# A change to a kernel

A Trainium2 kernel in Tile. Each change is traced through the code before it is run; then its result is given, and at the end why.

## The reference

~~~python
import numpy as np
import jax
import jax.numpy as jnp
def _softmax(x, axis=-1):
    return jax.nn.softmax(x, axis=axis)
def _gelu(x):
    return jax.nn.gelu(x, approximate=True)
def _silu(x):
    return jax.nn.silu(x)
def _sigmoid(x):
    return jax.nn.sigmoid(x)
def _layernorm(x, axis=-1, eps=1e-05):
    m = jnp.mean(x, axis=axis, keepdims=True)
    v = jnp.var(x, axis=axis, keepdims=True)
    return (x - m) / jnp.sqrt(v + eps)
def _scatter_add(tgt, idx, src, axis=0):
    return tgt.at[idx].add(src)
def _segment_sum(src, seg, n):
    return jax.ops.segment_sum(src, seg, n)
kernel_name = 'mk_prb_d1_jaxref_r4_eb16c9'
def setup_inputs(seed: int=0):
    np.random.seed(seed)
    _w = jnp.asarray
    def _L0_attn_setup():
        import jax, jax.numpy as jnp
        import numpy as np
        D_MODEL = 256
        STATE_DIM = 64
        BATCH = 4
        SEQ_LEN = 1024
        key = jax.random.key(seed)
        k_u, k_B, k_C = jax.random.split(key, 3)
        u = jax.random.normal(k_u, (BATCH, SEQ_LEN, D_MODEL), dtype=jnp.float32)
        log_lambda = jnp.linspace(2.94, 4.6, STATE_DIM, dtype=jnp.float32)
        B_w = jax.random.normal(k_B, (STATE_DIM, D_MODEL), dtype=jnp.float32) / np.sqrt(D_MODEL)
        C_w = jax.random.normal(k_C, (D_MODEL, STATE_DIM), dtype=jnp.float32) / np.sqrt(STATE_DIM)
        D = jnp.ones((D_MODEL,), dtype=jnp.float32)
        return {'u': u, 'log_lambda': log_lambda, 'B_w': B_w, 'C_w': C_w, 'D': D}
    _L0_attn_in = _L0_attn_setup()
    def _L0_ffn_setup():
        import jax, jax.numpy as jnp
        import numpy as np
        B, S, D, E, F = (4, 512, 256, 8, 1024)
        MIN_CAPACITY = 4
        def _make_waff():
            g = D // E
            scale = E / D
            w = np.zeros((E, D), np.float32)
            for i in range(E):
                w[i, i * g:(i + 1) * g] = scale
            return jnp.asarray(w)
        key = jax.random.key(seed)
        ks = jax.random.split(key, 6)
        inputs = jax.random.normal(ks[0], (B, S, D), dtype=jnp.float32)
        W1 = jax.random.normal(ks[1], (E, D, F), dtype=jnp.float32) * (1.0 / np.sqrt(D))
        b1 = jnp.zeros((E, F), dtype=jnp.float32)
        W2 = jax.random.normal(ks[2], (E, F, D), dtype=jnp.float32) * (1.0 / np.sqrt(F))
        b2 = jnp.zeros((E, D), dtype=jnp.float32)
        return {'inputs': inputs, 'waff': _make_waff(), 'W1': W1, 'b1': b1, 'W2': W2, 'b2': b2, 'affinity_threshold': jnp.float32(0.5)}
    _L0_ffn_in = _L0_ffn_setup()
    _d = {'L0_attn_u': _L0_attn_in['u'], 'L0_attn_log_lambda': _L0_attn_in['log_lambda'], 'L0_attn_B_w': _L0_attn_in['B_w'], 'L0_attn_C_w': _L0_attn_in['C_w'], 'L0_attn_D': _L0_attn_in['D'], 'L0_ffn_waff': _L0_ffn_in['waff'], 'L0_ffn_W1': _L0_ffn_in['W1'], 'L0_ffn_b1': _L0_ffn_in['b1'], 'L0_ffn_W2': _L0_ffn_in['W2'], 'L0_ffn_b2': _L0_ffn_in['b2'], 'L0_ffn_affinity_threshold': _L0_ffn_in['affinity_threshold']}
    _x0 = _d['L0_attn_u']
    _d['L0_attn_u'] = jax.random.normal(jax.random.fold_in(jax.random.key(seed), 1), (16, 512, 256), dtype=_x0.dtype)
    del _x0
    return _d
def reference(L0_attn_u, L0_attn_log_lambda, L0_attn_B_w, L0_attn_C_w, L0_attn_D, L0_ffn_waff, L0_ffn_W1, L0_ffn_b1, L0_ffn_W2, L0_ffn_b2, L0_ffn_affinity_threshold):
    def _L0_attn_ref(u, log_lambda, B_w, C_w, D):
        import jax, jax.numpy as jnp
        import numpy as np
        D_MODEL = 256
        STATE_DIM = 64
        BATCH = 4
        SEQ_LEN = 1024
        batch, seq_len, d = u.shape
        Bu = jnp.einsum('bld,nd->bln', u, B_w)
        lam = jax.nn.sigmoid(log_lambda)
        t = jnp.arange(seq_len, dtype=lam.dtype)
        kernel = lam[None, :] ** t[:, None]
        fft_len = 1
        while fft_len < 2 * seq_len:
            fft_len *= 2
        K_hat = jnp.fft.rfft(kernel, n=fft_len, axis=0)
        Bu_hat = jnp.fft.rfft(Bu, n=fft_len, axis=1)
        h_hat = K_hat[None, :, :] * Bu_hat
        h = jnp.fft.irfft(h_hat, n=fft_len, axis=1)[:, :seq_len, :]
        y = jnp.einsum('bln,dn->bld', h, C_w) + D * u
        return y
    def _L0_ffn_ref(inputs, waff, W1, b1, W2, b2, affinity_threshold):
        import jax, jax.numpy as jnp
        import numpy as np
        B, S, D, E, F = (4, 512, 256, 8, 1024)
        MIN_CAPACITY = 4
        def _make_waff():
            g = D // E
            scale = E / D
            w = np.zeros((E, D), np.float32)
            for i in range(E):
                w[i, i * g:(i + 1) * g] = scale
            return jnp.asarray(w)
        num = jnp.einsum('bsd,ed->bse', inputs, waff)
        x_norm = jnp.linalg.norm(inputs, axis=-1, keepdims=True)
        w_norm = jnp.linalg.norm(waff, axis=-1)
        aff = num / (x_norm * w_norm[None, None, :] + 1e-09)
        router_probs = jax.nn.softmax(aff, axis=-1)
        cap = jnp.floor(S * jax.nn.sigmoid(aff.mean() - affinity_threshold)).astype(jnp.int32)
        cap = jnp.minimum(jnp.maximum(cap, MIN_CAPACITY), S)
        tcr = jax.nn.one_hot(jnp.argmax(router_probs, axis=-1), E, dtype=inputs.dtype)
        order = jnp.argsort(-aff, axis=1)
        ranks = jnp.argsort(order, axis=1)
        ecr = (ranks < cap).astype(inputs.dtype)
        dispatch = tcr * ecr
        masks = jnp.moveaxis(dispatch, -1, 0)
        def body(acc, expert):
            W1e, b1e, W2e, b2e, me = expert
            xi = inputs * me[..., None]
            h = jax.nn.gelu(xi @ W1e + b1e, approximate=False)
            return (acc + (h @ W2e + b2e), None)
        out, _ = jax.lax.scan(body, jnp.zeros_like(inputs), (W1, b1, W2, b2, masks))
        return out
    x = L0_attn_u
    xn = _layernorm(x, axis=-1)
    x = x + _L0_attn_ref(xn, L0_attn_log_lambda, L0_attn_B_w, L0_attn_C_w, L0_attn_D) + _L0_ffn_ref(xn, L0_ffn_waff, L0_ffn_W1, L0_ffn_b1, L0_ffn_W2, L0_ffn_b2, L0_ffn_affinity_threshold)
    return x
_drawn_inputs = setup_inputs
def setup_inputs(seed=0):
    import zlib
    import numpy as np
    out = dict(_drawn_inputs(seed))
    spreads = {'L0_attn_D': (1.0, 0.2), 'L0_ffn_b1': (0.0, 0.302), 'L0_ffn_b2': (0.0, 0.1)}
    factors = {}
    for name, (base, spread) in spreads.items():
        noise = np.random.default_rng([zlib.crc32(name.encode()), seed]).standard_normal(out[name].shape)
        drawn = base * np.exp(spread * noise) if base else spread * noise
        out[name] = jnp.asarray(drawn.astype(out[name].dtype))
    for name, factor in factors.items():
        out[name] = (out[name] * factor).astype(out[name].dtype)
    return out
~~~

## The kernel

This version passes the check below. Parts that the changes do not touch are left out, as marked.

~~~python
from contextlib import ExitStack
import concourse.bass as bass
import concourse.tile as tile
from concourse import mybir
from concourse._compat import with_exitstack
from concourse.masks import make_identity
F32 = mybir.dt.float32
BF16 = mybir.dt.bfloat16
I32 = mybir.dt.int32
AF = mybir.ActivationFunctionType
ALU = mybir.AluOpType
AX = mybir.AxisListType
P = 128
B, S, D = 16, 512, 256
NS = 64
NE = 8
NF = 1024
NC = S // P
NT = B * NC
NTOK = B * S
ND = D // P
NFC = NF // P
HB = B // 2
HT = NT // 2
HTOK = NTOK // 2
PAIR = 2 * P
NP1 = 9
NP2 = (NTOK - NP1 * PAIR) // PAIR
NSING = NE
NG2 = NP2 + NSING
NHI1 = 2 * NP1
NHI2 = 2 * NP2 + NSING
WROW = ND * NF + NFC * D + NFC
NST = 4
ROW = NST + D
FAR = 16384.0
BIG = 8192.0
LN_EPS = 1e-5
# ... lines 39 to 57 left out
):
    nc = tc.nc
    PSUM = bass.MemoryType.PSUM
    dram = ctx.enter_context(tc.tile_pool(name="dram", bufs=1, space=bass.MemoryType.DRAM))
    row_d = dram.tile([NTOK, ROW], F32, name="row_d")
    z_d = dram.tile([NE, D], F32, name="z_d")
    x_rows = x.rearrange("b s d -> (b s) d")
    const = ctx.enter_context(tc.tile_pool(name="const", bufs=1))
    wpool = ctx.enter_context(tc.tile_pool(name="wpool", bufs=3))
    xsp = ctx.enter_context(tc.tile_pool(name="xs", bufs=3))
    hid = ctx.enter_context(tc.tile_pool(name="hid", bufs=2))
    held = ctx.enter_context(tc.tile_pool(name="held", bufs=NP1))
    ps_x = ctx.enter_context(tc.tile_pool(name="ps_x", bufs=1, space=PSUM))
    ps_h = ctx.enter_context(tc.tile_pool(name="ps_h", bufs=2, space=PSUM))
    ps_o = ctx.enter_context(tc.tile_pool(name="ps_o", bufs=1, space=PSUM))
    front_pools = ExitStack()
    fcon = front_pools.enter_context(tc.tile_pool(name="fcon", bufs=1))
    ident = const.tile([P, P], F32, name="ident")
    make_identity(nc, ident)
    ones = const.tile([P, P], F32, name="ones")
# ... lines 78 to 84 left out
    b2_sb = const.tile([NE, D], F32, name="b2_sb")
# ... lines 86 to 94 left out
    def iota(pattern, name, mult=0, base=0, dt=F32):
# ... lines 96 to 103 left out
    lam_all = fcon.tile([P, S], F32, name="lam_all")
# ... lines 105 to 109 left out
    with tc.tile_pool(name="ps_w", bufs=1, space=PSUM) as ps_w:
        pw = ps_w.tile([P, 2, NS + NE], F32, name="pw")
        for dc in range(ND):
            nc.tensor.matmul(out=pw[:, 0, :], lhsT=ones, rhs=wcat[:, dc, :], start=(dc == 0), stop=(dc == ND - 1))
        nc.vector.tensor_scalar(wmean, pw[:, 0, :], -1.0 / D, None, ALU.mult)
        for dc in range(ND):
            nc.vector.tensor_add(wide[:, 0, dc, 0 : NS + NE], wcat[:, dc, :], wmean)
            nc.vector.tensor_add(wide[:, 1, dc, NS : 2 * NS], wcat[:, dc, :NS], wmean[:, :NS])
            nc.vector.tensor_add(wide[:, 1, dc, 0:NE], wcat[:, dc, NS:], wmean[:, NS:])
        wsq = fcon.tile([P, ND, NE], F32, name="wsq")
        nc.vector.tensor_mul(wsq, wcat[:, :, NS:], wcat[:, :, NS:])
        for dc in range(ND):
            nc.tensor.matmul(out=pw[:, 1, :NE], lhsT=ones, rhs=wsq[:, dc, :], start=(dc == 0), stop=(dc == ND - 1))
        wss = const.tile([P, NE], F32, name="wss")
        nc.vector.tensor_copy(wss, pw[:, 1, :NE])
        wr = const.tile([P, NE], F32, name="wr")
        nc.scalar.activation(wn, wss, AF.Sqrt)
        nc.vector.tensor_scalar_max(wr, wn, 1e-30)
        nc.vector.reciprocal(wr, wr)
# ... lines 129 to 140 stand in the diff
    iota_hi = iota([[1, NHI2]], "iota_hi", dt=BF16)
    ones_b = const.tile([P, P], BF16, name="ones_b")
    nc.vector.tensor_copy(ones_b, ones)
    tri = const.tile([P, P], BF16, name="tri")
    nc.gpsimd.affine_select(
        out=tri, in_=ones_b, compare_op=ALU.is_gt, fill=0.0, base=0, pattern=[[1, P]], channel_multiplier=-1
    )
    vals = const.tile([P, 2, HT, 2], BF16, name="vals")
    u_i = iota([[1, NC]], "u_i", mult=NC, dt=I32)
    v_i = iota([[0, 1]], "v_i", mult=1, dt=I32)
    v_t = iota([[HB * 2, 2], [0, NC], [2, HB]], "v_t", base=1)
    v_f = const.tile([P, 1], F32, name="v_f")
# ... lines 153 to 156 left out
    for hf in range(2):
        nc.vector.tensor_copy(vals5[:, hf, :, :, 0], u_i.unsqueeze(2).to_broadcast([P, NC, HB]))
        nc.vector.tensor_scalar(vals5[:, hf, :, :, 1], v_t[:, hf, :, :], v_f, None, ALU.add)
    mvr = const.tile([P, B, NC, NST], F32, name="mvr")
    nc.gpsimd.memset(mvr, 0.0)
    numr = const.tile([P, S], F32, name="numr")
    aff = const.tile([P, 2, NC, HB, NE], F32, name="aff")
    disp = const.tile([P, 2, HT, NE], BF16, name="disp")
    rank = const.tile([P, 2, NE, HT], F32, name="rank")
    lo1 = const.tile([P, NT, P], BF16, name="lo1")
    pt1 = const.tile([P, HT, 2, NHI1], BF16, name="pt1")
    lo = const.tile([P, 2, HT], F32, name="lo")
    n1 = const.tile([P, NE], F32, name="n1")
    p1 = const.tile([P, NE], F32, name="p1")
    inv1 = const.tile([P, NHI1], I32, name="inv1")
    inv1n = const.tile([P, NHI1], I32, name="inv1n")
    inv_g = const.tile([P, NHI2], I32, name="inv_g")
    inv_s = const.tile([P, NHI2], I32, name="inv_s")
    gei1 = const.tile([P, NP1], I32, name="gei1")
    gei2 = const.tile([P, NG2], I32, name="gei2")
# ... lines 177 to 195 stand in the diff
            for dc in range(ND):
# ... lines 197 to 258 stand in the diff
            py = [ps_y.tile([P, 2, D], F32, name=f"py{h}") for h in range(2)]
            for k in range(2):
                c = 2 * c2 + k
                for h in range(2):
                    rows = slice(h * NS, (h + 1) * NS)
                    nc.tensor.matmul(
                        out=py[h][:, k, :], lhsT=hTc[rows, c, :], rhs=cw_sb[rows, :], start=True, stop=True
                    )
            for h in range(2):
                nc.scalar.copy(rows_out[h][:, 2 * c2 : 2 * c2 + 2, NST:], py[h])
        for h in range(2):
            b = 2 * q + h
            nc.scalar.dma_start(
                out=row_d[b * S : (b + 1) * S, :].rearrange("(p c) d -> p c d", p=P), in_=rows_out[h]
            )
    def urgent():
        return tc.high_priority()
    def small(pool, name, n=NE):
        return pool.tile([P, n], F32, name=name)
    def shifted(pool, name, v, add, bits):
        i = pool.tile([P, NE], I32, name=f"{name}_i")
        r = small(pool, name)
        nc.vector.tensor_scalar(i, v, float(add), None, ALU.add)
        nc.vector.tensor_single_scalar(i, i, bits, ALU.logical_shift_right)
        nc.vector.tensor_copy(r, i)
        return r
    def summed(pool, name, v):
        r = small(pool, name)
        nc.vector.tensor_tensor_scan(
# ... lines 288 to 294 stand in the diff
            return mvr[:, hf * HB : (hf + 1) * HB, :, k].rearrange("p b c -> p c b")
        q = rt.tile(shape, F32, name="q")
        nc.vector.tensor_mul(q, stat(1), stat(2))
        nc.vector.tensor_mul(q, q, stat(2))
# ... lines 299 to 304 stand in the diff
        nc.vector.tensor_add(xr, xr, xi)
        den = rt.tile(full, F32, name="den", tag="den")
        nc.vector.tensor_tensor(
            den,
            xr.rearrange("p c b -> p (c b)").unsqueeze(2).to_broadcast(full),
            wn.unsqueeze(1).to_broadcast(full),
            ALU.mult,
# ... lines 312 to 314 left out
        nc.vector.tensor_tensor(
            den.rearrange("p (c b) e -> p c b e", c=NC),
            den.rearrange("p (c b) e -> p c b e", c=NC),
            stat(2).unsqueeze(3).to_broadcast([P, NC, HB, NE]),
            ALU.mult,
        )
        pn = banks[0].tile([P, NC, HB * NE], F32, name="pn", tag=tags[0])
        rows = slice(hf * HB * NE, (hf + 1) * HB * NE)
        numc = numr.rearrange("k (p c) -> k c p", c=NC)
# ... lines 324 to 329 stand in the diff
        bneg = rt.tile(full, F32, name="bneg", tag="bneg")
        nc.vector.tensor_reduce(best, aff3, AX.X, ALU.max)
        e_neg3 = iota_e.unsqueeze(1).to_broadcast(full)
        nc.vector.tensor_tensor(bneg, aff3, best.unsqueeze(2).to_broadcast(full), ALU.is_equal)
        nc.vector.tensor_mul(bneg, bneg, e_neg3)
        nc.vector.tensor_reduce(best, bneg, AX.X, ALU.min)
        nc.vector.tensor_tensor(disp[:, hf], best.unsqueeze(2).to_broadcast(full), e_neg3, ALU.is_equal)
        by_e = disp[:, hf].rearrange("p t e -> p e t")
        pr = banks[1].tile([P, 2, NE, HT], F32, name="pp", tag=tags[1])
# ... lines 339 to 344 stand in the diff
            data0=ones_s[:, : NE * HT],
            data1=pr[:, 1].rearrange("p e t -> p (e t)"),
            initial=0.0,
            op0=ALU.mult,
            op1=ALU.add,
        )
        ex = rt.tile([P, NE, HT], F32, name="ex")
        nc.vector.tensor_sub(ex, run, pr[:, 1])
        first = small(rt, "first")
        count = small(rt, "count")
        nc.vector.tensor_copy(first, ex[:, :, 0])
        nc.vector.tensor_sub(count, run[:, :, HT - 1], first)
        return pr, ex, first, count
    def settle(hf, pr, ex, base):
        nc.vector.tensor_add(rank[:, hf], ex, pr[:, 0])
        nc.vector.tensor_tensor(
            rank[:, hf], rank[:, hf], base.unsqueeze(2).to_broadcast([P, NE, HT]), ALU.subtract
        )
    def experts_of(rt, tag, g_e, ge_i, ends):
        for g0, n, end in ends:
            ge = rt.tile([P, n, NE], F32, name=f"ge{tag}{g0}")
            nc.vector.tensor_tensor(
                ge,
                end.unsqueeze(1).to_broadcast([P, n, NE]),
                iota_g[:, :n].unsqueeze(2).to_broadcast([P, n, NE]),
                ALU.is_le,
            )
            nc.vector.tensor_reduce(g_e[:, g0 : g0 + n], ge, AX.X, ALU.add)
# ... lines 373 to 379 left out
        return hi
    def low_rows(hf, t0):
        nc.vector.tensor_tensor(
            lo1[:, hf * HT + t0 : hf * HT + t0 + CH, :],
            iota_lo.unsqueeze(1).to_broadcast([P, CH, P]),
# ... lines 385 to 392 stand in the diff
        room = small(rt, "room")
        before = small(rt, "before")
        nc.vector.tensor_sub(before, a_end, avail)
        nc.vector.tensor_scalar(room, before, -1.0, float(NP1), ALU.mult, ALU.add)
        nc.vector.scalar_tensor_tensor(out=p1, in0=room, scalar=0.0, in1=avail, op0=ALU.max, op1=ALU.min)
        g_e = small(rt, "g_e1", NP1)
        experts_of(rt, "a", g_e, gei1, ((0, NP1, a_end),))
# ... lines 400 to 403 left out
        settle(0, pr, ex, first)
# ... lines 405 to 407 left out
        nc.vector.tensor_tensor(far, rank[:, 0], lim.unsqueeze(2).to_broadcast(shape), ALU.is_ge)
        nc.vector.tensor_tensor(slot, rank[:, 0], off.unsqueeze(2).to_broadcast(shape), ALU.add)
# ... lines 410 to 424 left out
        for k in range(2):
            nc.vector.tensor_tensor(
                pt1[:, :, k, :], eq, vals[:, 0, :, k].unsqueeze(2).to_broadcast([P, HT, NHI1]), ALU.mult
            )
        pv = ps_o.tile([P, 2, NHI1], F32, name="pv1", tag="po")
        for t0 in range(0, HT, CH):
            low_rows(0, t0)
            with urgent():
# ... lines 433 to 438 left out
                        stop=(t == HT - 1),
                    )
        inv = small(rt, "inv1f", NHI1)
        nc.vector.tensor_scalar(inv, pv[:, 1, :], -1.0, 256.0, ALU.add, ALU.mult)
        nc.vector.tensor_tensor(inv, inv, pv[:, 0, :], ALU.add)
# ... lines 444 to 450 stand in the diff
        took = small(rt, "took")
        nc.vector.tensor_scalar_mul(took, p1, float(PAIR))
        left = small(rt, "left")
        nc.vector.tensor_add(left, n1, count)
        nc.vector.tensor_sub(left, left, took)
# ... lines 456 to 460 left out
        nc.vector.tensor_scalar(npf, p_0, -1.0, float(NP2), ALU.mult, ALU.add)
        nc.vector.scalar_tensor_tensor(out=npf, in0=npf, scalar=0.0, in1=np_e, op0=ALU.max, op1=ALU.min)
        rest = small(rt, "rest")
        nc.vector.scalar_tensor_tensor(
            out=rest, in0=npf, scalar=-float(PAIR), in1=left, op0=ALU.mult, op1=ALU.add
# ... lines 466 to 482 left out
        for hf in range(2):
# ... lines 484 to 529 left out
        nc.vector.tensor_scalar(inv, pv[:, 1, :], -1.0, 256.0, ALU.add, ALU.mult)
        nc.vector.tensor_add(inv, inv, pv[:, 0, :])
        nc.vector.tensor_scalar_max(inv_g, inv, 0.0)
        nc.vector.tensor_scalar(none, inv, 0.0, FAR, ALU.is_lt, ALU.mult)
        nc.vector.tensor_tensor(inv_s, inv, none, ALU.add)
    def bias_shares(zp):
        gb = zp.tile([P, NE * (NFC * NE + 1)], F32, name="gb")
        nc.vector.memset(gb, 0.0)
        nc.scalar.activation(
            gb.rearrange("p (e k) -> p e k", e=NE)[:, :, : NFC * NE].rearrange("p e (c m) -> p e c m", m=NE)[:, :, :, 0],
            b1_sb,
            AF.Gelu,
        )
        fold = zp.tile([P, NE], F32, name="fold")
        nc.vector.tensor_add(fold, ident[:, 0:NE], ident[:, 32 : 32 + NE])
        nc.vector.tensor_add(fold, fold, ident[:, 64 : 64 + NE])
# ... lines 546 to 578 stand in the diff
        )
# ... lines 580 to 588 stand in the diff
        return zb
    def turned(xn, n, px_pool):
        px = px_pool.tile([P, ND, PAIR], F32, name="px", tag="px")
        for dc in range(ND):
            for s in range(n):
                nc.tensor.transpose(px[:, dc, s * P : (s + 1) * P], xn[:, s, dc * P : (dc + 1) * P], ident)
# ... lines 595 to 601 stand in the diff
        b1s = ws[:, ND * NF + NFC * D :]
        hs = hid.tile([P, NFC, PAIR], F32, name="hs", tag="hs")
        for c2 in range(NFC // 2):
            ph = ps_h.tile([P, 2, PAIR], F32, name="ph", tag="ph")
            for k in range(2):
                c = 2 * c2 + k
                for dc in range(ND):
                    nc.tensor.matmul(
                        out=ph[:, k, :nt],
                        lhsT=w1s[:, dc * NF + c * P : dc * NF + (c + 1) * P],
                        rhs=xsT[:, dc, :nt],
                        start=(dc == 0),
                        stop=(dc == ND - 1),
                    )
# ... lines 616 to 623 stand in the diff
                nc.tensor.matmul(
                    out=po[:, s, :],
                    lhsT=hs[:, c, s * P : (s + 1) * P],
                    rhs=w2s[:, c * D : (c + 1) * D],
                    start=(c == 0),
                    stop=(c == NFC - 1),
                )
        return po
    def rows_of(src_x, src_row, inv, k0, n, stats_only=False):
        if stats_only:
            xs = xsp.tile([P, 2, D], F32, name="xs")
            yr = xsp.tile([P, 2, NST], F32, name="st")
        else:
            xs = fp.tile([P, 2, D], F32, name="sums", bufs=7)
            yr = fp.tile([P, 2, ROW], F32, name="yr", bufs=4)
        for s in range(n):
            gather(xs[:, s, :], src_x, inv[:, k0 + s : k0 + s + 1])
        for s in range(n):
            if stats_only:
                gather(
                    yr[:, s, :],
                    src_row.rearrange("t (k n) -> (t k) n", n=NST),
                    inv1n[:, k0 + s : k0 + s + 1],
                )
            else:
                gather(yr[:, s, :], src_row, inv[:, k0 + s : k0 + s + 1])
        return xs, yr
    def normal(xs, st, n):
        xn = xsp.tile([P, 2, D], F32, name="xn", bufs=2)
        for s in range(n):
            nc.vector.tensor_scalar(
                xn[:, s, :], xs[:, s, :], st[:, s, 0:1], st[:, s, 2:3], ALU.subtract, ALU.mult
            )
        return xn
    def rests(xs, yr, xn, n):
        v = fp.tile([P, 2, D], F32, name="v", tag="v")
        def over(t):
            return t.unsqueeze(1).to_broadcast([P, n, D])
        r = xs[:, :n, :]
        nc.vector.tensor_add(r, r, yr[:, :n, NST:])
        nc.vector.tensor_tensor(v[:, :n, :], xn[:, :n, :], over(d_sb), ALU.mult)
        nc.vector.tensor_add(r, r, v[:, :n, :])
        nc.vector.tensor_tensor(r, r, over(call), ALU.add)
    def finish(zb, y, r, inv, mslot, k0, n):
        v = fp.tile([P, 2, D], F32, name="w", tag="v")
        nc.vector.tensor_tensor(
            v[:, :n, :], y[:, :n, :], zb.unsqueeze(1).to_broadcast([P, n, D]), ALU.subtract
        )
        for s in range(n):
            nc.vector.scalar_tensor_tensor(
                out=r[:, s, :], in0=v[:, s, :], scalar=mslot[:, k0 + s : k0 + s + 1], in1=r[:, s, :],
                op0=ALU.mult, op1=ALU.add,
            )
            put = nc.gpsimd.indirect_dma_start(
                out=out,
                out_offset=bass.IndirectOffsetOnAxis(ap=inv[:, k0 + s : k0 + s + 1], axis=0),
                in_=r[:, s, :],
                in_offset=None,
                bounds_check=NTOK - 1,
                oob_is_err=False,
            )
            tc.declare_no_dep(put.ins, group="rows", reason="a token has one slot, and so one writer")
            tc.add_to_no_dep_group("rows", put.ins)
# ... lines 687 to 707 left out
    def capacity_mask(mk, pt2, ps):
# ... lines 709 to 721 left out
        nc.vector.tensor_scalar(junk, row, 0.0, None, ALU.is_ge, ALU.add, accum_out=cnt)
# ... lines 723 to 744 left out
        nc.vector.tensor_scalar(sel, row, least, None, ALU.is_gt, ALU.add, accum_out=cnt)
# ... lines 746 to 761 left out
        nc.vector.tensor_tensor(
# ... lines 763 to 765 left out
            ALU.mult,
        )
        mtok = mk.tile([P, NT], F32, name="mtok")
        nc.vector.tensor_reduce(mtok, own.rearrange("p h c (b e) -> p (h c b) e", e=NE), AX.X, ALU.add)
        for tag, pt, nt, nhi, mslot in (("1", pt1, HT, NHI1, mslot1), ("2", pt2, NT, NHI2, mslot2)):
            pk = ps.tile([P, nhi], F32, name=f"pk{tag}", tag="m")
            for t0 in range(0, nt, CH):
                ts = slice(t0, t0 + CH)
                mp = mk.tile([P, CH, nhi], BF16, name="mp", tag="mp", bufs=2)
                nc.vector.tensor_tensor(
                    mp, pt[:, ts, 1, :], mtok[:, ts].unsqueeze(2).to_broadcast([P, CH, nhi]), ALU.mult
                )
                with urgent():
                    for t in range(t0, t0 + CH):
                        nc.tensor.matmul(
# ... lines 781 to 807 stand in the diff
        tc.tile_pool(name="mk", bufs=1) as mk,
        tc.tile_pool(name="ps_f2", bufs=1, space=PSUM) as ps_f,
        tc.tile_pool(name="ps_x2", bufs=1, space=PSUM) as ps_x2,
# ... lines 811 to 818 stand in the diff
        nc.vector.tensor_copy(
# ... lines 820 to 881 stand in the diff
    from concourse.bass_utils import run_bass_kernel_spmd as _run
    def flat(name):
        return _np.asarray(inputs[name])
    w1 = flat("L0_ffn_W1").reshape(NE, ND, P, NF).transpose(0, 2, 1, 3).reshape(NE * P, ND * NF)
    w2 = flat("L0_ffn_W2").reshape(NE, NFC, P, D).transpose(0, 2, 1, 3).reshape(NE * P, NFC * D)
    b1 = flat("L0_ffn_b1").reshape(NE, NFC, P)
    u = flat("L0_attn_u")
    given = {
        "x": u,
        "xt": u.reshape(B // 2, 2, S, ND, P).transpose(0, 4, 1, 3, 2).reshape(B // 2, P, 2 * ND * S),
# ... lines 892 to 896 left out
        "w": _np.concatenate([w1, w2, b1.transpose(0, 2, 1).reshape(NE * P, NFC)], axis=1),
        "b1": b1.transpose(2, 0, 1).reshape(P, NE * NFC),
# ... lines 899 to 914 left out
~~~

## The check

Each version is built for the chip and then run in the instruction-level simulator with its race detector on. The run must end, and the outputs must be finite and agree with the reference within bounds. A version can fail by a data race, a semaphore race, a deadlock, NaN or inf, wrong values, a read of memory that it has not written, or a refusal by the build. The simulator fills memory that was never written with NaN and refuses most reads of bytes that still belong to an earlier tile. Tile gives a tile its slot at its first write; tiles of one tag take their slots in the order in which the code first writes them, while other ready work may be reordered; a deadlock over slots is found when the kernel is built. The race detector takes semaphore waits and drains, with what follows from them, as order. Queue order serves between TensorE's matmuls and transposes, except in the row-tile case below; on another engine it does not order a compute instruction's write after an earlier compute instruction's read, whatever the distance. It also counts as data races, when nothing orders them, two engines on one PSUM bank and 32-partition quadrant, reads included; two matmuls from different row tiles of one tiling mode into one bank and quadrant; and two Pool instructions in which different Q7 cores both read or both write the same 16 partitions, the cores being counted from each operand's start partition. A wait on an engine's compute instruction covers its earlier compute instructions. Most reads of SBUF or PSUM bytes last written under another tensor's name are refused, padding included.

## Change 1, to the kernel above

~~~diff
--- before.py
+++ after.py
@@ -129,12 +129,6 @@
         nc.vector.tensor_mul(wr, wr, wss)
         nc.vector.tensor_add(wn, wn, wr)
         nc.vector.tensor_scalar_mul(wn, wn, 0.25 * D**0.5)
-    mask8 = fcon.tile([2 * NC, NC], F32, name="mask8")
-    nc.vector.tensor_add(mask8, ident[: 2 * NC, 0:NC], ident[: 2 * NC, NC : 2 * NC])
-    sel2 = const.tile([2 * NC, 2], F32, name="sel2")
-    nc.vector.tensor_reduce(sel2, ident[: 2 * NC, : 2 * NC].rearrange("p (h c) -> p h c", h=2), AX.X, ALU.add)
-    sel8 = fcon.tile([2 * NC, 2, NS], F32, name="sel8")
-    nc.vector.tensor_copy(sel8, sel2.unsqueeze(2).to_broadcast([2 * NC, 2, NS]))
     iota_e = iota([[1, NE]], "iota_e", base=-NE)
     iota_g = iota([[1, NP2]], "iota_g")
     iota_lo = iota([[1, P]], "iota_lo", dt=BF16)
@@ -177,19 +171,18 @@
     mslot1 = const.tile([P, NHI1], F32, name="mslot1")
     mslot2 = const.tile([P, NHI2], F32, name="mslot2")
     call = const.tile([P, D], F32, name="call")
-    def load(q):
-        xt2 = fin.tile([P, 2, ND, S], F32, name="xt2", bufs=2)
+    NQ = B // 2
+    xts, x4s, burs, hTs, halfs, prss = {}, {}, {}, {}, {}, {}
+    def load(q, xt2=None, x4=None):
+        xt2 = xt2 or fin.tile([P, 2, ND, S], F32, name="xt2", bufs=2)
         nc.sync.dma_start(out=xt2, in_=xt[q].rearrange("p (h dc s) -> p h dc s", h=2, dc=ND))
-        x4s = []
+        xts[q] = xt2
         for h in range(2):
-            x4 = fin.tile([P, NC, D], F32, name="x4", bufs=4)
-            nc.sync.dma_start(out=x4, in_=x[2 * q + h].rearrange("(p c) d -> p c d", p=P))
-            x4s.append(x4)
-        return xt2, x4s
-    def front(q, loaded):
-        xt2, x4s = loaded
-        bs = slice(2 * q, 2 * q + 2)
-        bur = fin.tile([P, S], F32, name="bur", bufs=2)
+            t = x4[h] if x4 else fin.tile([P, NC, D], F32, name="x4", bufs=4)
+            nc.sync.dma_start(out=t, in_=x[2 * q + h].rearrange("(p c) d -> p c d", p=P))
+            x4s[q, h] = t
+    def project(q):
+        bur = burs[q] = held.tile([P, S], F32, name="bur", tag="y")
         for h in range(2):
             pb = ps_f.tile([P, S], F32, name="pb", tag="f")
             m = P if h else NS + NE
@@ -197,62 +190,65 @@
                 nc.tensor.matmul(
                     out=pb[:m, :],
                     lhsT=wide[:, h, dc, :m],
-                    rhs=xt2[:, h, dc, :],
+                    rhs=xts[q][:, h, dc, :],
                     start=(dc == 0),
                     stop=(dc == ND - 1),
                 )
             rows = slice(h * NS, (h + 1) * NS)
             nrow = (1 - h) * NS
-            nc.scalar.copy(bur[rows, :], pb[rows, :])
             npart = fin.tile([P, S], F32, name="npart", bufs=2)
             nc.scalar.copy(npart[nrow : nrow + NE, :], pb[nrow : nrow + NE, :])
             k = 2 * q + h
-            queue = nc.gpsimd if q < B // 4 else nc.scalar
+            queue = nc.gpsimd if q < NQ // 2 else nc.scalar
             queue.dma_start(out=numr[k * NE : (k + 1) * NE, :], in_=npart[nrow : nrow + NE, :])
+            nc.scalar.copy(bur[rows, :], pb[rows, :])
+    def moments(q):
         for h in range(2):
             st = fin.tile([P, NC, 6], F32, name="st", bufs=2)
             for c in range(NC):
-                nc.vector.bn_stats(out=st[:, c, :], in_=x4s[h][:, c, :])
+                nc.vector.bn_stats(out=st[:, c, :], in_=x4s[q, h][:, c, :])
             for c in range(NC):
                 nc.vector.bn_aggr(out=mvr[:, 2 * q + h, c, 0:2], in_=st[:, c, :])
-        var, rs = mvr[:, bs, :, 1], mvr[:, bs, :, 2]
+    def roots(q):
+        r2 = fin.tile([P, 2, NC], F32, name="r2", bufs=2)
         r0 = fin.tile([P, 2, NC], F32, name="r0", bufs=2)
+        nc.vector.tensor_scalar(
+            r2, mvr[:, 2 * q : 2 * q + 2, :, 1], 0.25, 0.25 * LN_EPS, ALU.mult, ALU.add
+        )
+        nc.scalar.activation(r0, r2, AF.Sqrt)
+        halfs[q] = r0, r2
+    def inverses(q):
+        r0, r2 = halfs[q]
+        rs = mvr[:, 2 * q : 2 * q + 2, :, 2]
         r1 = fin.tile([P, 2, NC], F32, name="r1", bufs=2)
-        r2 = fin.tile([P, 2, NC], F32, name="r2", bufs=2)
-        nc.vector.tensor_scalar(r2, var, 0.25, 0.25 * LN_EPS, ALU.mult, ALU.add)
-        nc.scalar.activation(r0, r2, AF.Sqrt)
         nc.vector.reciprocal(r1, r0)
         nc.vector.tensor_mul(r1, r1, r2)
         nc.vector.tensor_add(r1, r1, r0)
         nc.vector.reciprocal(rs, r1)
-        rsc = fin.tile([P, 2 * NC], F32, name="rsc", bufs=2)
-        nc.vector.tensor_copy(rsc.rearrange("p (h c) -> p h c", h=2), rs)
-        pr = ps_f.tile([2 * NC, P], F32, name="pr", tag="f")
-        nc.tensor.transpose(pr, rsc, ident)
-        rs8 = fin.tile([2 * NC, P, NC], F32, name="rs8", bufs=1)
-        nc.vector.tensor_tensor(
-            rs8,
-            pr.unsqueeze(2).to_broadcast([2 * NC, P, NC]),
-            mask8.unsqueeze(1).to_broadcast([2 * NC, P, NC]),
-            ALU.mult,
-        )
-        prs = ps_f.tile([P, S], F32, name="prs", tag="f")
-        nc.tensor.matmul(
-            out=prs,
-            lhsT=sel8.rearrange("k h n -> k (h n)"),
-            rhs=rs8.rearrange("k p c -> k (p c)"),
-            start=True,
-            stop=True,
-        )
-        nc.vector.tensor_mul(bur, bur, prs)
-        hT = fin.tile([P, S], F32, name="hT", bufs=2)
+    def scaled(q):
+        prs = ps_f.tile([P, NC, P], F32, name="prs", tag="f")
+        for c in range(NC):
+            for h in range(2):
+                nc.tensor.matmul(
+                    out=prs[h * NS : (h + 1) * NS, c, :],
+                    lhsT=mvr[:, 2 * q + h, c, 2:3].to_broadcast([P, NS]),
+                    rhs=ident,
+                    start=True,
+                    stop=True,
+                )
+        prss[q] = prs
+    def recur(q):
+        bur = burs[q].rearrange("n (p c) -> n c p", c=NC)
+        nc.vector.tensor_mul(bur, bur, prss[q])
+        hT = hTs[q] = fin.tile([P, S], F32, name="hT", bufs=2)
         nc.vector.tensor_tensor_scan(
-            out=hT, data0=lam_all, data1=bur, initial=0.0, op0=ALU.mult, op1=ALU.add
-        )
-        hTc = hT.rearrange("n (p c) -> n c p", c=NC)
+            out=hT, data0=lam_all, data1=burs[q], initial=0.0, op0=ALU.mult, op1=ALU.add
+        )
+    def outputs(q):
+        hTc = hTs[q].rearrange("n (p c) -> n c p", c=NC)
         rows_out = []
         for h in range(2):
-            yr = fin.tile([P, NC, ROW], F32, name="yrow", bufs=2)
+            yr = fin.tile([P, NC, ROW], F32, name="yrow", bufs=4)
             nc.scalar.copy(yr[:, :, 0:NST], mvr[:, 2 * q + h, :, :])
             rows_out.append(yr)
         for c2 in range(NC // 2):
@@ -288,7 +284,7 @@
             out=r, data0=ones_s[:, :NE], data1=v, initial=0.0, op0=ALU.mult, op1=ALU.add
         )
         return r
-    def ranks(hf, rt, banks, tags):
+    def ranks(hf, rt, banks, tags, meanwhile=(None, None, None)):
         shape = [P, NC, HB]
         full = [P, HT, NE]
         def stat(k):
@@ -299,6 +295,8 @@
         xr = rt.tile(shape, F32, name="xr")
         xi = rt.tile(shape, F32, name="xi")
         nc.scalar.activation(xr, q, AF.Sqrt)
+        if meanwhile[0]:
+            meanwhile[0]()
         nc.vector.tensor_scalar_max(xi, xr, 1e-30)
         nc.vector.reciprocal(xi, xi)
         nc.vector.tensor_mul(xi, xi, q)
@@ -324,6 +322,8 @@
         with urgent():
             for c in range(NC):
                 nc.tensor.transpose(pn[:, c, :], numc[rows, c, :], ident[rows, rows])
+        if meanwhile[1]:
+            meanwhile[1]()
         aff3 = aff[:, hf].rearrange("p c b e -> p (c b) e")
         nc.vector.tensor_tensor(aff3, den, pn.rearrange("p c (b e) -> p (c b) e", e=NE), ALU.mult)
         best = rt.tile([P, HT], F32, name="best")
@@ -339,6 +339,8 @@
         with urgent():
             nc.tensor.matmul(out=pr[:, 1], lhsT=ones_b, rhs=by_e, start=True, stop=True)
             nc.tensor.matmul(out=pr[:, 0], lhsT=tri, rhs=by_e, start=True, stop=True)
+        if meanwhile[2]:
+            meanwhile[2]()
         run = rt.tile([P, NE, HT], F32, name="run")
         nc.vector.tensor_tensor_scan(
             out=run.rearrange("p e t -> p (e t)"),
@@ -385,8 +387,8 @@
             lo[:, hf, t0 : t0 + CH].unsqueeze(2).to_broadcast([P, CH, P]),
             ALU.is_equal,
         )
-    def first_routing(rt):
-        pr, ex, first, count = ranks(0, rt, (ps_h, ps_h), ("ph", "ph"))
+    def first_routing(rt, meanwhile):
+        pr, ex, first, count = ranks(0, rt, (ps_h, ps_h), ("ph", "ph"), meanwhile)
         nc.vector.tensor_copy(n1, count)
         avail = shifted(rt, "avail", count, 0, 8)
         a_end = summed(rt, "a_end", avail)
@@ -444,7 +446,7 @@
         nc.vector.tensor_copy(inv1, inv)
         return nc.vector.tensor_scalar_mul(inv1n, inv, float(ROW // NST))
     def second_routing(rt, pt2, ps):
-        pr, ex, first, count = ranks(1, rt, (ps_f, ps), ("f", "m"))
+        pr, ex, first, count = ranks(1, rt, (ps, ps), ("m", "m"))
         base = small(rt, "base2")
         nc.vector.tensor_sub(base, first, n1)
         settle(1, pr, ex, base)
@@ -546,33 +548,38 @@
         crow = zp.tile([P, D], F32, name="crow")
         nc.vector.memset(crow, 0.0)
         pz = ps_f.tile([P, 2, D], F32, name="pz", tag="f")
-        for e in range(NE):
-            for c in range(NFC):
-                i = e * NFC + c
-                if c % 4 == 0:
-                    w2s = zp.tile([P, 4, D], F32, name="w2s", bufs=2)
-                    k = ND * NF + c * D
-                    nc.sync.dma_start(
-                        out=w2s, in_=w[e * P : (e + 1) * P, k : k + 4 * D].rearrange("p (c d) -> p c d", c=4)
-                    )
-                j = i % 3
+        w2 = {}
+        def load_w2(i):
+            e, c = divmod(4 * i, NFC)
+            w2[i] = zp.tile([P, 4, D], F32, name="w2s", bufs=2)
+            k = ND * NF + c * D
+            nc.sync.dma_start(
+                out=w2[i], in_=w[e * P : (e + 1) * P, k : k + 4 * D].rearrange("p (c d) -> p c d", c=4)
+            )
+        def products(i):
+            for c in range(4):
+                m = 4 * i + c
+                j = m % 3
+                e = m // NFC
                 nc.tensor.matmul(
                     out=pz[32 * j : 32 * j + NE, 0, :],
-                    lhsT=gb[:, i * NE : (i + 1) * NE],
-                    rhs=w2s[:, c % 4, :],
-                    start=(i < 3),
-                    stop=(i >= NE * NFC - 3),
+                    lhsT=gb[:, m * NE + 0 : (m + 1) * NE],
+                    rhs=w2[i][:, c, :],
+                    start=(m < 3),
+                    stop=(m >= NE * NFC - 3),
                 )
-        for j in range(3):
-            nc.scalar.copy(crow[32 * j : 32 * j + NE, :], pz[32 * j : 32 * j + NE, 0, :])
-        pca = ps_f.tile([P, 2, D], F32, name="pca", tag="f")
-        nc.tensor.matmul(out=pca[:, 0, :], lhsT=ones, rhs=crow, start=True, stop=False)
-        nc.tensor.matmul(out=pca[:, 0, :], lhsT=ones[:NE, :], rhs=b2_sb, start=False, stop=True)
-        nc.tensor.matmul(out=pca[:NE, 1, :], lhsT=fold, rhs=crow, start=True, stop=True)
-        nc.scalar.copy(call, pca[:, 0, :])
-        z8 = zp.tile([NE, D], F32, name="z8")
-        nc.scalar.copy(z8, pca[:NE, 1, :])
-        nc.scalar.dma_start(out=z_d, in_=z8)
+        def shares():
+            for j in range(3):
+                nc.scalar.copy(crow[32 * j : 32 * j + NE, :], pz[32 * j : 32 * j + NE, 0, :])
+            pca = ps_f.tile([P, 2, D], F32, name="pca", tag="f")
+            nc.tensor.matmul(out=pca[:, 0, :], lhsT=ones, rhs=crow, start=True, stop=False)
+            nc.tensor.matmul(out=pca[:, 0, :], lhsT=ones[:NE, :], rhs=b2_sb, start=False, stop=True)
+            nc.tensor.matmul(out=pca[:NE, 1, :], lhsT=fold, rhs=crow, start=True, stop=True)
+            nc.scalar.copy(call, pca[:, 0, :])
+            z8 = zp.tile([NE, D], F32, name="z8")
+            nc.scalar.copy(z8, pca[:NE, 1, :])
+            nc.scalar.dma_start(out=z_d, in_=z8)
+        return load_w2, products, shares
     def gather(t, src, idx):
         nc.gpsimd.indirect_dma_start(
             out=t, out_offset=None, in_=src, in_offset=bass.IndirectOffsetOnAxis(ap=idx, axis=0)
@@ -580,9 +587,9 @@
     def expert(g, gei):
         return nc.sync.value_load(gei[0:1, g : g + 1], min_val=0, max_val=NE - 1)
     def weights(e):
-        ws = wpool.tile([P, WROW], F32, name="ws")
-        start = nc.sync.dma_start(out=ws, in_=w[bass.ds(e * P, P), :])
-        return ws, start.ins
+        ws = wpool.tile([P, WROW], F32, name="ws", tag="ws")
+        nc.sync.dma_start(out=ws, in_=w[bass.ds(e * P, P), :])
+        return ws
     def bias_row(e):
         zb = fp.tile([P, D], F32, name="zb", bufs=3)
         nc.sync.dma_start(out=zb, in_=z_d[bass.ds(e, 1), :].to_broadcast([P, D]))
@@ -595,7 +602,7 @@
         xsT = hid.tile([P, ND, PAIR], F32, name="xsT")
         nc.vector.tensor_copy(xsT[:, :, : n * P], px[:, :, : n * P])
         return xsT
-    def hidden(ws, xsT, n, po_pool, between=None):
+    def hidden(ws, xsT, n, po_pool, between):
         nt = n * P
         w1s = ws[:, : ND * NF]
         w2s = ws[:, ND * NF : ND * NF + NFC * D]
@@ -616,8 +623,7 @@
             for k in range(2):
                 c = 2 * c2 + k
                 nc.scalar.activation(hs[:, c, :nt], ph[:, k, :nt], AF.Gelu, bias=b1s[:, c : c + 1])
-            if c2 == NFC // 4 and between is not None:
-                between()
+            between(c2)
         po = po_pool.tile([P, 2, D], F32, name="po", tag="po")
         for s in range(n):
             for c in range(NFC):
@@ -781,27 +787,71 @@
                             out=pk, lhsT=lo1[:, t, :], rhs=mp[:, t - t0, :], start=(t == 0), stop=(t == nt - 1)
                         )
             nc.vector.tensor_single_scalar(mslot, pk, 0.0, ALU.is_gt)
-    held_y = []
-    def first_group(g, ws):
-        rows = rows_of(x_rows, row_d[:HTOK, :], inv1, 2 * g, 2, stats_only=True)
-        po = hidden(ws, turned(normal(*rows, 2), 2, ps_x), 2, ps_o)
-        y = held.tile([P, 2, D], F32, name="y")
-        nc.scalar.copy(y, po)
-        held_y.append(y)
-    NQ = B // 2
+    PE, DVE, ACT, POOL, SP = (e.engine for e in (nc.tensor, nc.vector, nc.scalar, nc.gpsimd, nc.sync))
+    wss = {}
+    rows = {}
+    def fetch1(g):
+        wss[g] = weights(expert(g, gei1))
+    def gather1(g):
+        if g < NP1:
+            rows[g] = rows_of(x_rows, row_d[:HTOK, :], inv1, 2 * g, 2, stats_only=True)
+    HQ = NQ // 2
     with front_pools:
         fin = front_pools.enter_context(tc.tile_pool(name="fin", bufs=2))
         rt1 = front_pools.enter_context(tc.tile_pool(name="rt1", bufs=1))
         ps_f = front_pools.enter_context(tc.tile_pool(name="ps_f", bufs=2, space=PSUM))
         ps_y = front_pools.enter_context(tc.tile_pool(name="ps_y", bufs=1, space=PSUM))
-        for q in range(NQ // 2):
-            front(q, load(q))
-        loaded = [load(q) for q in range(NQ // 2, NQ // 2 + 2)]
-        routed = first_routing(rt1).ins
-        ahead = [weights(expert(g, gei1)) for g in range(3)]
-        for q in range(NQ // 2, NQ):
-            with tc.issue_after(ahead[-1][1]), tc.issue_after(routed):
-                front(q, loaded[q - NQ // 2] if q < NQ // 2 + 2 else load(q))
+        with tc.manual_schedule(engines={PE, DVE, ACT, POOL, SP}):
+            for q in range(HQ + 2):
+                load(q)
+            x_late = wpool.tile([P, WROW], F32, name="x_late", tag="ws")
+            late = [
+                dict(
+                    xt2=hid.tile([P, 2, ND, S], F32, name="xt_late", tag="hs"),
+                    x4=[
+                        x_late[:, k * NC * D : (k + 1) * NC * D].rearrange("p (c d) -> p c d", c=NC)
+                        for k in (2 * j, 2 * j + 1)
+                    ],
+                )
+                for j in range(2)
+            ]
+            load(HQ + 2, **late[0])
+            for q in range(HQ):
+                project(q)
+                moments(q)
+                roots(q)
+                if q > 0:
+                    scaled(q - 1)
+                    recur(q - 1)
+                inverses(q)
+                if q > 1:
+                    outputs(q - 2)
+            def meanwhile_roots():
+                scaled(HQ - 1)
+            def meanwhile_products():
+                outputs(HQ - 2)
+                project(HQ)
+            def meanwhile_ranks():
+                recur(HQ - 1)
+                outputs(HQ - 1)
+                project(HQ + 1)
+            routed = first_routing(rt1, (meanwhile_roots, meanwhile_products, meanwhile_ranks)).ins
+            fetch1(0)
+            load(HQ + 3, **late[1])
+            fetch1(1)
+            gather1(0)
+            gather1(1)
+            gather1(2)
+        with tc.issue_after(routed):
+            for q in range(HQ, NQ):
+                if q > HQ + 1:
+                    project(q)
+                moments(q)
+                roots(q)
+                inverses(q)
+                scaled(q)
+                recur(q)
+                outputs(q)
     with (
         tc.tile_pool(name="fp", bufs=2) as fp,
         tc.tile_pool(name="pt", bufs=1) as ptp,
@@ -811,8 +861,6 @@
         tc.tile_pool(name="ps_o2", bufs=1, space=PSUM) as ps_o2,
         tc.tile_pool(name="ps_m", bufs=1, space=PSUM) as ps_m,
     ):
-        for g in range(NP1):
-            first_group(g, (ahead[g] if g < len(ahead) else weights(expert(g, gei1)))[0])
         pt2 = ptp.tile([P, NT, 2, NHI2], BF16, name="pt2")
         second_routing(mk, pt2, ps_m)
         affc = mk.tile([P, NC, P], F32, name="affc", tag="affc")
@@ -820,62 +868,89 @@
             affc.rearrange("p c (h k) -> p h c k", h=2), aff.rearrange("p h c b e -> p h c (b e)")
         )
         capacity_mask(mk, pt2, ps_m)
-        with urgent():
-            bias_shares(mk)
-        order = []
+        load_w2, products, shares = bias_shares(mk)
+        order = list(range(NP1))
         for g in range(NP2):
-            order.append(g)
+            order.append(NP1 + g)
             if g % 3 == 1:
-                order.append(NP2 + g // 3)
-        assert len(order) == NG2
-        span = [(2 * g, 2) if g < NP2 else (NP2 + g, 1) for g in order]
-        rows, xns, xsTs, zbs, wss = {}, {}, {}, {}, {}
+                order.append(NP1 + NP2 + g // 3)
+        steps = NP1 + NG2
+        assert len(order) == steps
+        xns, xsTs, zbs = {}, {}, {}
+        def span(i):
+            g = order[i] - NP1
+            return (2 * i, 2) if g < 0 else (2 * g, 2) if g < NP2 else (NP2 + g, 1)
         def gathered(i):
-            if i < NG2:
-                rows[i] = rows_of(x_rows, row_d, inv_g, *span[i])
+            if i < NP1:
+                gather1(i)
+            elif i < steps:
+                rows[i] = rows_of(x_rows, row_d, inv_g, *span(i))
         def summed_up(i):
-            if i < NG2:
-                xns[i] = normal(*rows[i], span[i][1])
-                rests(*rows[i], xns[i], span[i][1])
+            if i < steps:
+                n = span(i)[1]
+                with urgent():
+                    xns[i] = normal(*rows[i], n)
+                if i >= NP1:
+                    rests(*rows[i], xns[i], n)
         def turn(i):
-            if i < NG2:
-                xsTs[i] = turned(xns[i], span[i][1], (ps_x, ps_x2)[i % 2])
+            if i < steps:
+                with urgent():
+                    xsTs[i] = turned(xns[i], span(i)[1], (ps_x, ps_x2)[i % 2])
         def fetched(i):
-            if i < NG2:
-                e = expert(order[i], gei2)
-                wss[i] = weights(e)[0]
+            if i < NP1:
+                fetch1(i)
+            elif i < steps:
+                e = expert(order[i] - NP1, gei2)
+                wss[i] = weights(e)
                 zbs[i] = bias_row(e)
         AHEAD = 4
-        with tc.manual_schedule(engines={nc.tensor.engine, nc.vector.engine, nc.gpsimd.engine, nc.sync.engine}):
-            for i in range(AHEAD):
-                gathered(i)
-            fetched(0)
-            fetched(1)
+        FIRST = 3
+        pieces = list(range(NE * NFC // 4))
+        held_y = {}
+        waiting = None
+        done = 0
+        with tc.manual_schedule(engines={PE, DVE, POOL, SP}):
             summed_up(0)
             turn(0)
             summed_up(1)
-            done = 0
-            late = None
-            for i in range(NG2):
+            for i in range(steps):
                 fetched(i + 2)
-                if i > 0:
-                    finish(zbs[i - 1], po, rows[i - 1][0], inv_s, mslot2, *span[i - 1])
-                gathered(i + AHEAD)
-                n = span[i][1]
-                def between():
-                    turn(i + 1)
-                po = hidden(wss[i], xsTs[i], n, (ps_o, ps_o2)[i % 2], between)
+                if i >= NP1:
+                    zbs[i] = bias_row(expert(order[i] - NP1, gei2))
+                if i > NP1:
+                    finish(zbs[i - 1], po, rows[i - 1][0], inv_s, mslot2, *span(i - 1))
+                if i + 3 < NP1:
+                    gathered(i + 3)
+                elif i + 3 == NP1:
+                    for k in range(AHEAD):
+                        gathered(NP1 + k)
+                elif i >= NP1:
+                    gathered(i + AHEAD)
+                now = [pieces.pop(0) for _ in range(4) if pieces] if FIRST <= i < NP1 else []
+                for k in now:
+                    load_w2(k)
+                def between(c2):
+                    if c2 == NFC // 4:
+                        turn(i + 1)
+                    if c2 < len(now):
+                        products(now[c2])
+                po = hidden(wss[i], xsTs[i], span(i)[1], (ps_o, ps_o2)[i % 2], between)
+                if now and not pieces:
+                    shares()
+                if i < NP1:
+                    held_y[i] = held.tile([P, 2, D], F32, name="y", tag="y")
+                    nc.scalar.copy(held_y[i], po)
                 summed_up(i + 2)
-                if late is not None:
-                    zb, rows1 = late
+                if waiting is not None:
+                    zb, rows1 = waiting
                     rests(*rows1, normal(*rows1, 2), 2)
                     finish(zb, held_y[done], rows1[0], inv1, mslot1, 2 * done, 2)
                     done += 1
-                    late = None
-                elif i % 3 == 1 and done < NP1:
-                    late = (bias_row(expert(done, gei1)), rows_of(x_rows, row_d, inv1, 2 * done, 2))
-            finish(zbs[NG2 - 1], po, rows[NG2 - 1][0], inv_s, mslot2, *span[NG2 - 1])
-        assert done == NP1 and late is None
+                    waiting = None
+                elif i > NP1 and (i - NP1) % 3 == 1 and done < NP1:
+                    waiting = (bias_row(expert(done, gei1)), rows_of(x_rows, row_d, inv1, 2 * done, 2))
+            finish(zbs[steps - 1], po, rows[steps - 1][0], inv_s, mslot2, *span(steps - 1))
+        assert done == NP1 and waiting is None and not pieces
 def kernel(**inputs):
     import concourse.bacc as _bacc
     import numpy as _np
~~~

### Trace

1. Hunks in order.
- a. Removes `mask8`, `sel2`, `sel8`.
- Splits `front` into `project`, `moments`, `roots`, `inverses`, `scaled`, `recur`, `outputs`. `bur` moves to pool `held`, tag "y". `prs` becomes [P, NC, P] on `ps_f` tag "f", written by 8 matmuls. `yrow` goes to bufs=4.
- c. `ranks` and `first_routing` take three callbacks.
- d. `second_routing` puts `pn` and `pp` both on `ps_m` tag "m".
- e. `bias_shares` returns `load_w2`, `products`, `shares`; `pz` and `pca` on tag "f", `w2s` bufs=2, DRAM tile `z_d`.
- f. `ws` gets tag "ws"; `between(c2)` is called on every trip.
- The first part of the front runs under a manual schedule, the rest under `tc.issue_after(routed)`. New `x_late` (tag "ws") and `xt_late` (tag "hs"); early `fetch1` and `gather1`.
- h. The first groups join the main loop, `steps` = 9+31 = 40. `fetched` calls `bias_row`, and the loop gains a second `bias_row`. `held_y` uses tag "y".

2. Does `scaled` give the right factor? `lhsT` is a [128, 64] broadcast of rstd for token p*NC+c and `rhs=ident`, so out[n, p] = rstd[p, c]. `recur` views `bur` as "n (p c) -> n c p", the layout of `prs[n, c, p]`. `prs` is 4*128*4 = 2048 bytes, one bank. Every matmul is start and stop, and the Trainium skill, "PSUM — Partial Sum Buffer", states that the first-matmul flag clears bits and not data, so earlier columns survive. All have K=128 from partition 0, one row tile; the outputs start at partitions 0 and 64, which are column tiles. The values match the removed mask path.

3. Tag "y" and tag "f" in the front. `held` has 9 slots; 8 `bur` tiles of 2048 bytes, each released by `recur`, precede the 9 `y` tiles of 2*256*4 = 2048 bytes. Tag "f" has 2 slots, written in order pb, pb per `project`, then `prs`. In the q loop `scaled(q-1)` is followed at once by `recur(q-1)`. In the callbacks `prs(3)` stays live until `meanwhile_ranks`, so `project(4)` passes both `pb` through the other slot; each is freed by ScalarE copies that need only `npart` and a free `bur`. Slow but not circular.

4. Late loads. `xt2` has 2 slots and six loads are written first on SP; load q waits for `project(q-2)`, which needs only earlier loads. `load(5)` waits for `project(3)` and `moments(3)`, both before the routing. Tag "ws" (3 slots, WROW = 2048+2048+8 = 4104) holds `x_late`, `ws(0)`, `ws(1)`; `x_late` uses 4*1024 = 4096 columns, each written by `load` before `moments(6)` and `moments(7)` read it. Tag "hs": two `xt_late` of 2*2*512*4 = 8192 bytes, equal to `hs` at 8*256*4, freed by `project(6)` and `project(7)` before the first `hidden`. `gather1(0..2)` fills the 3 slots of `xs` and `st`; `row_d[:HTOK]` is written by `outputs(0..3)`, all traced earlier.

5. Tag "m", one slot. `pn` is last read by the `aff3` multiply, and `pp` depends on `disp`, which follows from `aff3`. The slot is free when `pp` is first written. Later tiles of the tag in `second_routing` lie in left-out lines.

6. When does `shares()` run? `pieces` has 8*8/4 = 16 entries, four per step from i=3: steps 3, 4, 5, 6. `if now and not pieces` fires at i=6. The first `bias_row` in the loop comes from `fetched(i + 2)` at i=7, for index 9. `z_d` is therefore written before its first read in trace order. `products` keeps m = 0..63 in order with the same start and stop rule as before.

7. Do four `load_w2` fit 2 slots? At i=3 SP issues `fetched(5)`, then w2[0..3]. w2[2] waits for `products(0)` and w2[3] for `products(1)`, both on TensorE inside `hidden(3)`, which needs `ws(3)`, fetched at i=1, and w2[0], w2[1], issued earlier on SP. `ws(5)` waits for `ws(2)`, freed by `hidden(2)`. The waits resolve.

8. Tag `zb`, bufs=3. `fetched(i)` for i >= 9 ends with `zbs[i] = bias_row(e)`, and the loop repeats `zbs[i] = bias_row(expert(order[i] - NP1, gei2))` at step i. The second tile B_i replaces the first tile A_i in the dict, so A_i is written and never read; it is free once its DMA lands. Writes in order:
- i=7: A9. i=8: A10. i=9: A11, B9.
- i=10: A12, B10, then `finish` reads B9. End of step: (10-9)%3 = 1, so W0 from `waiting`.
- i=11: live are B10 and W0. A13 takes the third slot and frees it. B11 takes it. `finish` reads B10; W0 is read at the end of the step.
- i=12: live is B11; A14, B12.
The peak is 3 live tiles, at i=11, 14, ..., 35 (nine `waiting` groups, opened at 10..34). No `zb` write waits on a VectorE instruction that itself waits behind it on SP: B11 needs only A13's release. At i=38 and 39 `fetched` does nothing. B_i carries the same expert as `wss[i]`, so the values hold.

9. A side effect of A_i: no compute reads it, so is its read of `z_d` or its slot reuse unordered? Tile orders A9 after the `z_d` write and releases each tile after its accessors, its own DMA write included. The next writer of the slot waits on that release. The duplicate adds 31 `value_load` calls on SP; a register limit for these is something the Trainium skill does not say.

10. Row gathers. For i+3 < 9, `gathered(i+3)` needs an `xs` slot, freed by `normal` of group i, traced at `summed_up` two steps earlier. At i=6 four `sums` and `yr` tiles are gathered, filling `yr` (bufs=4). `summed_up(9)` runs at i=7 and `summed_up(10)` at i=8, freeing two `yr`. From i=9 `gathered(i+4)` continues at 13, so no index is skipped or repeated. At i=10: `yr` 12, 13, 14 live after `summed_up(11)` at i=9; `summed_up(12)` frees one, and `waiting` takes one. `sums` at i=10: 10..14 plus the waiting one is 6; at i=11, 10 is finished and 15 added, within 7.

11. `rests` needs `call`. `rests` for index 9 runs at the end of i=7, and `call` is written in `shares()` at i=6. `mslot1` and `mslot2` come from `capacity_mask`, traced before the loop. `span(i)` gives (2g, 2) and (NP2+g, 1) as before, with 8 singles for g%3 = 1 in 0..22.

12. PSUM. `ps_x` 1, `ps_h` 2, `ps_o` 1 banks plus four second-phase pools of one slot make 8. `pz` holds the single "f" slot from i=3 to 6; `pca` follows after the three `crow` copies release it. With `pn` moved to "m", nothing else printed takes "f". SBUF: `yrow` grows by 2*4160 bytes, `bur` (4096) and `rs8` (2048) leave `fin`; the total cannot be formed.

13. No printed line gives a certain fault. The riskiest new accesses are the doubled `zb` writes against bufs=3, closed by the peak of 3 in step 8, and the `z_d` read, closed by `if now and not pieces: shares()` at i=6. Behind them stand a slot deadlock under the manual schedule and a build refusal for registers, space or the broadcast `lhsT`. The forecast is a pass with moderate confidence.

Verdict before the run: it passes the check (chance of passing: 57 in 100).

### Result

The version passed the check.

## Why change 1 passed

A near version produced NaN or inf:

~~~text
NonfiniteError: z_d_58 has 32768 nan elements, 100%
~~~

From that version to this one:

~~~diff
--- before.py
+++ after.py
@@ -916,4 +916,6 @@
             for i in range(steps):
                 fetched(i + 2)
+                if i >= NP1:
+                    zbs[i] = bias_row(expert(order[i] - NP1, gei2))
                 if i > NP1:
                     finish(zbs[i - 1], po, rows[i - 1][0], inv_s, mslot2, *span(i - 1))
@@ -925,5 +927,5 @@
                 elif i >= NP1:
                     gathered(i + AHEAD)
-                now = [pieces.pop(0) for _ in range(3) if pieces] if FIRST <= i < NP1 else []
+                now = [pieces.pop(0) for _ in range(4) if pieces] if FIRST <= i < NP1 else []
                 for k in now:
                     load_w2(k)
~~~

The tightest place is the first read of `z_d`. Only `shares()` writes it (`nc.scalar.dma_start(out=z_d, in_=z8)`), and it runs at `if now and not pieces`. The first reader is `bias_row`, reached through `fetched(i + 2)` at i=7, where index 9 takes the branch `elif i < steps`. The deciding rule comes from the code and from Tile's dependency tracking: a read waits only for writes traced before it.

`pieces` has 16 entries. With `range(4)` from `FIRST = 3`, steps 3, 4, 5 and 6 take four each, so `shares()` is traced at i=6, one step before the first read.

The near version has `range(3)`: steps 3 to 7 take 15 pieces and step 8 the last, so `shares()` is traced at i=8, after `hidden`. The `bias_row` calls at i=7 and at the top of i=8 then read `z_d` before any write. The simulator fills unwritten memory with NaN, which matches "z_d_58 has 32768 nan elements, 100%": 32768 = 128 * 256, the `to_broadcast([P, D])` view of one row. The message does not name the instruction; it is likely the read at i=7.

The other hunk of the diff, the second `bias_row` for `i >= NP1`, does not remove the reads made by `fetched` at i=7 and i=8; the `range(4)` line is what puts the write before them. The same line protects `call`, first read by `rests` for index 9 at the end of i=7. A run on the chip: not run.

The trace in hindsight. Step 6 decided it: 16 pieces at four per step put `shares()` at i=6, before the first `bias_row` at i=7. Step 11 closed the matching read of `call`.

Step 10 holds as read at i=10: 12 and 13 are live after `summed_up(11)` at i=9, and 14 is gathered at i=10. The count reaches 4 at i=11 (13, 14, 15 and the `waiting` tile) and stays within 4.

The pass settles, for build and simulator only, the doubts on registers (step 9), SBUF space (step 12), the broadcast `lhsT` and slot deadlock. Step 5 rested on left-out lines for later "m" tiles, and step 12, whose pools are all printed, on the same left-out tiles of `ps_m` fitting one bank.

To carry over. When a producer is split into pieces spread over loop steps, compute the step at which its final write is traced and compare it with the first read, counting prefetch offsets such as `fetched(i + 2)`.
